# A change to a kernel

A Trainium2 kernel in raw Bass. Each change is traced through the code before it is run; then its result is given, and at the end why.

## The inputs

From the reference program:

~~~python
kernel_name = 'mk_flamingo_gated_d2_seqx_r8_b98d10'
~~~

The reference program's inputs, by name, type and shape:

~~~text
x: float32 [32, 128, 128]
ctx_1024: float32 [32, 128, 128]
g_xattn: float32 [2]
g_ffn: float32 [2]
L0_xattn_Wq: float32 [128, 128]
L0_xattn_bq: float32 [128]
L0_xattn_Wk: float32 [128, 128]
L0_xattn_bk: float32 [128]
L0_xattn_Wv: float32 [128, 128]
L0_xattn_bv: float32 [128]
L0_xattn_Wo: float32 [128, 128]
L0_xattn_bo: float32 [128]
L0_ffn_ln_scale: float32 [128]
L0_ffn_ln_bias: float32 [128]
L0_ffn_attn_w: float32 [128, 128]
L0_ffn_attn_b: float32 [128]
L0_ffn_gate_w: float32 [8, 128]
L0_ffn_w1: float32 [8, 128, 512]
L0_ffn_b1: float32 [8, 512]
L0_ffn_w2: float32 [8, 512, 128]
L0_ffn_b2: float32 [8, 128]
L0_ffn_next_w: float32 [128, 128]
L0_ffn_next_b: float32 [128]
L1_xattn_Wq: float32 [128, 1024]
L1_xattn_Wk: float32 [128, 1024]
L1_xattn_Wv: float32 [128, 1024]
L1_xattn_Wo: float32 [1024, 128]
L1_xattn_bo: float32 [128]
L1_ffn_router_w: float32 [8, 128]
L1_ffn_gate_w: float32 [8, 352, 128]
L1_ffn_up_w: float32 [8, 352, 128]
L1_ffn_down_w: float32 [8, 128, 352]
~~~

## The kernel

This version passes the check below. Parts that the changes do not touch are left out, as marked.

~~~python
from contextlib import ExitStack
import numpy as np
import concourse.bass as bass
from concourse import mybir
ALU = mybir.AluOpType
ACT = mybir.ActivationFunctionType
F32 = mybir.dt.float32
F16 = mybir.dt.float16
BF16 = mybir.dt.bfloat16
I32 = mybir.dt.int32
AX = mybir.AxisListType
P = 128
B = 32
# ... lines 14 to 20 left out
I1 = 352
CHUNKS = ((0, 128), (128, 128), (256, 96))
EPS = 1e-5
TILES = B + E - 1
AHEAD = 8
TILES_STEP = 3
LISTED = TILES + 2 * TILES_STEP
REGION = B * P + P
# ... lines 29 to 32 left out
SPLIT_STEP = SPLIT // (SPLIT_TO - SPLIT_FROM)
ROW = P + 4
def both_products(nc, out, pairs, start=True, stop=True):
    last = None
    for n, (lhsT, rhs) in enumerate(pairs):
        last = nc.tensor.matmul(out, lhsT, rhs, start=start and n == 0, stop=stop and n == len(pairs) - 1,
                                skip_group_check=True)
    return last
class Setup:
    pass
def prepare(nc, ctx, normed, raw, A, k):
    def sb(name, shape, dt=F32):
        return ctx.enter_context(nc.sbuf_tensor(name, shape, dt))
    k.x_sb = sb("x_sb", [P, B + AHEAD, ROW])
# ... lines 47 to 49 left out
    k.ident = sb("ident", [P, P])
# ... lines 51 to 69 left out
    k.w_hi = sb("w_hi", [P, SPLIT], F16)
    k.w_lo = sb("w_lo", [P, SPLIT], F16)
    gate, up, wqk = slice(0, E * I1), slice(E * I1, 2 * E * I1), slice(2 * E * I1, SPLIT)
    k.gate_hi, k.gate_lo = (t[:, gate].rearrange("p (e i) -> p e i", e=E) for t in (k.w_hi, k.w_lo))
    k.up_hi, k.up_lo = (t[:, up].rearrange("p (e i) -> p e i", e=E) for t in (k.w_hi, k.w_lo))
    k.wqk_hi, k.wqk_lo = (t[:, wqk].rearrange("p (w t n) -> p w t n", w=2, n=P) for t in (k.w_hi, k.w_lo))
    k.downT = sb("downT", [P, 3, E, P])
    k.routerT = sb("routerT", [P, E])
    k.tile_expert = sb("tile_expert", [1, TILES // TILES_STEP], I32)
    k.tile_row = sb("tile_row", [1, LISTED], I32)
    k.empty_row = sb("empty_row", [P, ROW])
    k.expert_rows = nc.dram_tensor("expert_rows", (E * REGION + (LISTED - B) * P, ROW), F32, kind="Internal").ap()
    k.rows_cleared = ctx.enter_context(nc.semaphore("rows_cleared"))
    k.x_landed = ctx.enter_context(nc.semaphore("x_landed"))
    k.ffn0_landed = ctx.enter_context(nc.semaphore("ffn0_landed"))
    k.norms = Norms(nc, normed, k)
    k.pick_strip = k.norms.xn[:, 1, 1].rearrange("p u n -> p (u n)").bitcast(BF16).rearrange("p (j n) -> p j n", j=4)
    k.w_raw = raw.enter_context(nc.sbuf_tensor("w_raw", [P, SPLIT], F32))
    k.wvT = raw.enter_context(nc.sbuf_tensor("wvT", [P, H // 2, P], F32))
# ... lines 89 to 94 stand in the diff
        def tb(name, shape, dt=F32):
            return tmp.enter_context(nc.sbuf_tensor(name, shape, dt))
        def sem(name):
            return tmp.enter_context(nc.semaphore(name))
        small = tb("small", [P, 6, P])
        numbers = tb("numbers", [P, B], I32)
        router = tb("router", [E, P])
        router_c = tb("router_c", [E, P])
        router_bn = tb("router_bn", [E, 8])
        banks = [tmp.enter_context(nc.psum_tensor(f"setup_bank{n}", [P, 512], F32)) for n in range(7)]
        names = "small_landed g_landed tg_ready zeroed const_ready moved_ready split_hi numbered centred".split()
        small_landed, g_landed, tg_ready, zeroed, const_ready, moved_ready, split_hi, numbered, centred = map(sem, names)
        with nc.Block() as block:
            @block.sync
            def _(sp):
                for g, name in enumerate(("g_xattn", "g_ffn")):
                    sp.dma_start(k.gates[:, 2 * g:2 * g + 2], on_all(A[name])).then_inc(g_landed, 16)
                for n, name in enumerate(("L0_xattn_Wq", "L0_xattn_Wk", "L0_xattn_Wv", "L0_xattn_Wo",
                                          "L0_ffn_attn_w", "L0_ffn_next_w")):
                    sp.dma_start(small[:, n, :], A[name]).then_inc(small_landed, 16)
                sp.dma_start(router[:, :], A["L1_ffn_router_w"]).then_inc(small_landed, 16)
                load_tokens(sp, A, k, 0, k.x_landed)
                for n, name in enumerate(("L0_xattn_bq", "L0_xattn_bk")):
                    sp.dma_start(k.bias0[:, n:n + 1], column(A[name])).then_inc(k.x_landed, 16)
                sp.dma_start(k.bv0[:, :], on_all(A["L0_xattn_bv"])).then_inc(k.x_landed, 16)
                for n, name in enumerate(("L0_xattn_bo", "L1_xattn_bo")):
                    sp.dma_start(k.bo[:, n, :], on_all(A[name])).then_inc(k.x_landed, 16)
                sp.wait_ge(zeroed, 8)
                sp.dma_start(k.expert_rows[E * REGION:, :].rearrange("(j p) w -> p j w", p=P),
                             k.empty_row[:, :].rearrange("p (a w) -> p a w", a=1).broadcast_to([P, LISTED - B, ROW])).then_inc(k.rows_cleared, 16)
            @block.gpsimd
            def _(pool):
# ... lines 127 to 149 left out
            def _(act):
# ... lines 151 to 153 left out
            def _(pe):
# ... lines 155 to 161 left out
            def _(dve):
# ... lines 163 to 193 left out
def keep_awake(nc, k, bank, count):
    for n in range(count):
        nc.tensor.matmul(bank[:, :], k.pick_half[:, 0, :], k.pick_half[:, 0:4, :].rearrange("p h n -> p (h n)"), start=True, stop=True)
# ... lines 197 to 200 left out
LOADS = 4
FIRST_LOADS = 16 * (2 + 5)
TOKEN_LOADS = 16 * 2 * (LOADS - 1)
def load_tokens(sp, A, k, n, landed):
    some = slice(n * (B // LOADS), (n + 1) * (B // LOADS))
    sp.dma_start(k.x_sb[:, some, 0:P], A["x"][some].rearrange("b t d -> t b d")).then_inc(landed, 16)
    sp.dma_start(k.ctx_sb[:, some, :], A["ctx_1024"][:, some]).then_inc(landed, 16)
def load_weights(nc, sp, A, k):
    ffn0 = 0
    at = 0
    for name, width in (("L1_ffn_gate_w", E * I1), ("L1_ffn_up_w", E * I1), ("L1_xattn_Wq", H * HD1), ("L1_xattn_Wk", H * HD1)):
        sp.dma_start(k.w_raw[:, at:at + width], A[name]).then_inc(k.split_landed, 16)
        at += width
    for t, name in ((k.wvT, "L1_xattn_Wv"), (k.wo1, "L1_xattn_Wo")):
        sp.dma_start(t[:, :, :], A[name].rearrange("(j p) n -> p j n", p=P)).then_inc(k.late_landed, 16)
    for n, name in enumerate(("L0_ffn_ln_scale", "L0_ffn_ln_bias", "L0_ffn_attn_b", "L0_ffn_next_b")):
        sp.dma_start(k.ffn_cols[:, n:n + 1], column(A[name])).then_inc(k.ffn0_landed, 16)
        ffn0 += 16
    sp.dma_start(k.w1[:, :, :], A["L0_ffn_w1"].rearrange("e d h -> d e h")).then_inc(k.ffn0_landed, 16)
    sp.dma_start(k.w2[:, :, :, :].rearrange("p e c n -> p (e c) n"),
                 A["L0_ffn_w2"].rearrange("e (c p) n -> p (e c) n", p=P)).then_inc(k.ffn0_landed, 16)
    with nc.allow_non_contiguous_dma(reason="small bias columns"):
        sp.dma_start(k.b1[:, :, :].rearrange("p e c -> p (e c)"),
# ... lines 224 to 237 stand in the diff
class Norms:
    def __init__(self, nc, ctx, k):
        def sb(name, shape):
            return ctx.enter_context(nc.sbuf_tensor("n_" + name, shape, F32))
        def sem(name):
            return ctx.enter_context(nc.semaphore("n_" + name))
        self.nc, self.k = nc, k
        self.carrier = sb("carrier", [P, 3])
        self.half = sb("half", [P, 2])
        self.bn = sb("bn", [P, 2, 2, 6])
        self.stats = sb("stats", [P, 2, 2, 2])
        self.var = sb("var", [P, 2, 2])
        self.rstd = sb("rstd", [P, 2, 2])
        self.xn = sb("xn", [P, 2, 2, 2, P])
        self.primed, self.bn_done, self.stats_ready, self.var_ready, self.rstd_ready, self.once_ready, self.twice_ready = map(
            sem, "primed bn_done stats_ready var_ready rstd_ready once_ready twice_ready".split())
    def x(self, n):
        return self.k.x_sb[:, bass.ds(n, 1), 0:P].rearrange("p a n -> p (a n)")
    def prime(self, dve):
        nc = self.nc
        nc.vector.memset(self.half[:, :], -0.5).then_inc(self.primed, 1)
        nc.vector.memset(self.carrier[:, 0:2], 0.0).then_inc(self.primed, 1)
        dve.wait_ge(self.primed, 2)
    def statistics(self, dve, g, w, s):
        nc = self.nc
        if s == 1:
            dve.wait_ge(self.once_ready, 2 * g + 2)
        for u in range(2):
            nc.vector.bn_stats(self.bn[:, s, u, :], self.xn[:, w, 0, u, :] if s else self.x(2 * g + u)).then_inc(self.bn_done, 1)
        alone(nc, dve, self.carrier, self.bn_done, 4 * g + 2 * s + 2)
        for u in range(2):
            nc.vector.bn_aggr(self.stats[:, s, u, :], self.bn[:, s, u, :]).then_inc(self.stats_ready, 1)
        dve.wait_ge(self.stats_ready, 4 * g + 2 * s + 2)
        nc.vector.tensor_scalar(self.var[:, s, :], self.stats[:, s, :, 1], EPS, None, ALU.add).then_inc(self.var_ready, 1)
# ... lines 272 to 274 left out
    def normalised(self, dve, g, w, s):
        dve.wait_ge(self.rstd_ready, 2 * g + s + 1)
        for u in range(2):
            self.nc.vector.tensor_scalar(self.xn[:, w, s, u, :], self.xn[:, w, 0, u, :] if s else self.x(2 * g + u),
                                         self.stats[:, s, u, 0:1], self.rstd[:, s, u:u + 1], ALU.subtract, ALU.mult)\
                .then_inc(self.twice_ready if s else self.once_ready, 1)
def prepare_second_layer(nc, k, norms):
    with ExitStack() as ctx:
        def sem(name):
            return ctx.enter_context(nc.semaphore("w_" + name))
# ... lines 285 to 290 left out
        with nc.Block() as block:
            @block.gpsimd
            def _(pool):
# ... lines 294 to 297 left out
            def _(pe):
                pe.wait_ge(k.late_landed, 16 * 2)
                for u in range(2):
                    for t in range(4):
                        for half in range(2):
                            some = slice(HD1 * half, HD1 * half + HD1)
# ... lines 304 to 307 left out
            def _(act):
# ... lines 309 to 312 left out
            def _(dve):
# ... lines 314 to 337 left out
def first_attention(nc, A, k):
    R = 4
    DEEP = 4
    FIRST, LAST = -5, B + 3
    LOOP = (1, 7)
    with ExitStack() as ctx:
        def sb(name, shape, dt=F32):
            return ctx.enter_context(nc.sbuf_tensor("l0_" + name, shape, dt))
        def sem(name):
            return ctx.enter_context(nc.semaphore("l0_" + name))
        carrier = sb("carrier", [P, 3])
        taker = sb("taker", [P, 2])
        bn = sb("bn", [P, 2, 6])
        stats = sb("stats", [P, 2, 2])
# ... lines 352 to 354 left out
        T_hi = sb("T_hi", [P, P], F16)
        T_lo = sb("T_lo", [P, P], F16)
# ... lines 357 to 368 left out
        front_bank, stack_bank, misc_bank, sum_bank = (
            ctx.enter_context(nc.psum_tensor(f"l0_{name}", [P, 512], F32)) for name in ("front", "stack_bank", "misc", "sum_bank"))
# ... lines 371 to 376 left out
        def row(t, n):
            return t[:, bass.ds(n, 1), 0:P].rearrange("p a n -> p (a n)")
        def every_step(engine, step):
            for n in range(FIRST, DEEP * LOOP[0]):
                step(n, n, lambda ahead, n=n: 0 <= n + ahead < B)
            with engine.Fori(*LOOP) as i:
                for s in range(DEEP):
                    step(DEEP * i + s, DEEP * LOOP[0] + s, lambda ahead: True)
            for n in range(DEEP * LOOP[1], LAST):
                step(n, n, lambda ahead, n=n: 0 <= n + ahead < B)
        with nc.Block() as block:
            @block.sync
            def _(sp):
# ... lines 390 to 396 left out
            def _(dve):
# ... lines 398 to 406 left out
                def statistics(n, s):
                    if s == B // LOADS:
                        dve.wait_ge(tokens_landed, TOKEN_LOADS)
                    if s >= 2:
                        dve.wait_ge(xn_ready, n - 1)
                    nc.vector.bn_stats(bn[:, s % 2, :], row(k.x_sb, n)).then_inc(bn_done, 1)
                    alone(nc, dve, carrier, bn_done, n + 1)
                    nc.vector.bn_aggr(stats[:, s % 2, :], bn[:, s % 2, :]).then_inc(stats_ready, 1)
                def transposed_lo(n):
                    dve.wait_ge(T_hi_ready, n + 1)
                    nc.vector.tensor_tensor(T_lo[:, :], front_bank[:, 0:P], T_hi[:, :], ALU.subtract).then_inc(T_lo_ready, 1)
# ... lines 418 to 480 left out
                def step(n, s, live):
                    if not live(5):
                        return
                    b, w = n + 5, (s + 5) % 2
                    pool.wait_ge(stats_ready, b + 1)
                    if s + 5 >= 2:
                        pool.wait_ge(T_moved, b - 1)
                    normalise(nc, pool, stats[:, w, :], row(k.x_sb, b), xn[:, w, 0, :], work[:, w, :], norm_step, 3 * b).then_inc(xn_ready, 1)
                    nc.gpsimd.tensor_copy(row(k.cT_hi, b), row(k.ctx_sb, b)).then_inc(cT_hi_ready, 1)
                    pool.wait_ge(cT_hi_ready, b + 1)
                    nc.gpsimd.tensor_tensor(row(k.cT_lo, b), row(k.ctx_sb, b), row(k.cT_hi, b), ALU.subtract).then_inc(cT_ready, 1)
                    pool.wait_ge(xn_ready, b + 1)
                    nc.gpsimd.tensor_tensor(taker[:, 1:2], taker[:, 0:1], taker[:, 0:1], ALU.add)
                    nc.gpsimd.tensor_tensor(row(k.x_sb, b), row(k.x_sb, b), bias_row[:, :], ALU.add).then_inc(bias_added, 1)
                def split(c):
                    some = bass.ds(c * SPLIT_STEP, SPLIT_STEP)
                    nc.gpsimd.tensor_copy(k.w_hi[:, some], k.w_raw[:, some]).then_inc(w_hi_ready, 1)
                    pool.wait_ge(w_hi_ready, c + 1)
                    nc.gpsimd.tensor_tensor(k.w_lo[:, some], k.w_raw[:, some], k.w_hi[:, some], ALU.subtract)
# ... lines 500 to 511 left out
                def transposed_hi(n):
                    act.wait_ge(T_moved, n + 1)
                    nc.scalar.activation(T_hi[:, :], front_bank[:, 0:P], ACT.Copy).then_inc(T_hi_ready, 1)
# ... lines 515 to 548 left out
                def transpose(n, s):
                    pe.wait_ge(xn_ready, n + 1)
                    if s >= 1:
                        pe.wait_ge(qk_lo_ready, 2 * n)
                    if s >= 4:
                        pe.wait_ge(V_ready, n - 3)
                    nc.tensor.transpose(front_bank[:, 0:P], xn[:, s % 2, 0, :], k.ident[:, :]).then_inc(T_moved, 1)
# ... lines 556 to 668 left out
def first_ffn(nc, A, k, norms):
    with ExitStack() as ctx:
        def sb(name, shape, dt=F32):
            return ctx.enter_context(nc.sbuf_tensor("f0_" + name, shape, dt))
# ... lines 673 to 677 left out
        hid = sb("hid", [P, H0, 2 * P])
        eoT = sb("eoT", [P, 2 * P])
        outT = sb("outT", [P, 2 * P])
        t_bank, attn_bank, *hid_bank, eo_bank, next_bank = (
            ctx.enter_context(nc.psum_tensor(f"f0_bank{n}", [P, 512], F32)) for n in range(8))
# ... lines 683 to 686 left out
        with nc.Block() as block:
            @block.sync
            def _(sp):
# ... lines 690 to 692 left out
            def _(dve):
# ... lines 694 to 730 left out
            def _(pool):
# ... lines 732 to 740 left out
            def _(act):
# ... lines 742 to 744 left out
                def hidden(g, e):
                    for c in range(H0):
                        act.wait_ge(hid_done, H0 * g + c + 1)
                        nc.scalar.activation(hid[:, c, :], hid_bank[c][:, 0:2 * P], ACT.Gelu, bias=k.b1[:, e, c:c + 1])\
                            .then_inc(hid_ready, 1)
# ... lines 750 to 759 left out
            def _(pe):
                pe.wait_ge(k.ffn0_landed, k.ffn0_total)
                def transpose(g, w):
                    pe.wait_ge(norms.twice_ready, 2 * g + 2)
                    for s in range(2):
                        for u in range(2):
                            last = nc.tensor.transpose(t_bank[:, (2 * s + u) * P:(2 * s + u + 1) * P], norms.xn[:, w, s, u, :], k.ident[:, :])
                    last.then_inc(T_moved, 1)
# ... lines 768 to 797 left out
def second_attention(nc, k):
    Q = 4
    with ExitStack() as ctx:
        def sb(name, shape, dt=F32):
            return ctx.enter_context(nc.sbuf_tensor("l1_" + name, shape, dt))
        def sem(name):
            return ctx.enter_context(nc.semaphore("l1_" + name))
        carrier = sb("carrier", [P, 3])
        taker = sb("taker", [P, 8])
        bn = sb("bn", [P, 2, 6])
        stats = sb("stats", [P, 2, 2])
# ... lines 809 to 811 left out
        T_hi = sb("T_hi", [P, P], F16)
        T_lo = sb("T_lo", [P, P], F16)
# ... lines 814 to 830 left out
        before = sb("before", [P, P], BF16)
# ... lines 832 to 852 left out
        a_bank, b_bank, pv_bank = (
            [ctx.enter_context(nc.psum_tensor(f"l1_{name}{n}", [P, 512], F32)) for n in range(2)]
            for name in ("a", "b", "pv"))
        names = ("primed bn_done stats_ready norm_step xn_ready bias_added T_moved T_hi_ready T_lo_ready qk_done qk_ready qk_hi_ready qk_lo_ready "
                 "z_done Z_ready scored max_ready maxT_moved maxT_ready shifted exp_done pv_done inv_ready "
                 "summed x_done consts ones_ready rowsT_moved rowsT_ready routed chosen chose ranked placing slots_ready scattered "
                 "tiling ends_ready").split()
        (primed, bn_done, stats_ready, norm_step, xn_ready, bias_added, T_moved, T_hi_ready, T_lo_ready, qk_done, qk_ready, qk_hi_ready, qk_lo_ready,
         z_done, Z_ready, scored, max_ready, maxT_moved, maxT_ready, shifted, exp_done, pv_done, inv_ready,
         summed, x_done, consts, ones_ready, rowsT_moved, rowsT_ready, routed, chosen, chose, ranked, placing, slots_ready, scattered,
         tiling, ends_ready) = map(sem, names)
        SIDE = 2 * (P + 1)
        HALVES = tuple(slice(HD1 * n, HD1 * n + HD1) for n in range(2))
        def row(t, n):
            return t[:, bass.ds(n, 1), 0:P].rearrange("p a n -> p (a n)")
        with nc.Block() as block:
# ... lines 869 to 877 stand in the diff
                    nc.vector.bn_stats(bn[:, w, :], row(k.x_sb, n)).then_inc(bn_done, 1)
                    alone(nc, dve, carrier, bn_done, n + 1)
                    nc.vector.bn_aggr(stats[:, w, :], bn[:, w, :]).then_inc(stats_ready, 1)
                nc.vector.memset(carrier[:, 0:2], 0.0).then_inc(primed, 1)
                nc.vector.memset(work[:, :, 2:3], -0.5).then_inc(primed, 1)
                nc.vector.memset(work[:, :, 3:4], EPS).then_inc(primed, 1)
                dve.wait_ge(primed, 3)
                statistics(0, 0)
                statistics(1, 1)
                nc.vector.memset(neg_max[:, :], 0.0).then_inc(primed, 1)
                nc.vector.memset(Z[:, :, :, P:P + 1], 1.0).then_inc(primed, 1)
                nc.vector.tensor_scalar(bias_row[:, :], k.bo[:, 1, :], k.tg[:, 1:2], None, ALU.mult).then_inc(primed, 1)
                nc.vector.memset(taker[:, :], 0.0).then_inc(summed, 4)
                dve.wait_ge(summed, 4)
                nc.vector.memset(qk[:, 0, 0, 0:1], 0.0).then_inc(qk_lo_ready, 4)
                nc.vector.memset(acc[:, :, :], 0.0).then_inc(x_done, 2)
                def transposed_lo(n):
                    dve.wait_ge(T_hi_ready, n + 1)
                    nc.vector.tensor_tensor(T_lo[:, :], tz_bank[:, 0:P], T_hi[:, :], ALU.subtract).then_inc(T_lo_ready, 1)
# ... lines 897 to 982 left out
                def step(n, u, route=None, first=False):
# ... lines 984 to 1048 left out
                done = [0]
# ... lines 1050 to 1081 left out
            def _(pool):
# ... lines 1083 to 1089 left out
                def bias(n, column):
# ... lines 1091 to 1139 left out
            def _(act):
                act.wait_ge(primed, 6)
                nc.scalar.activation(carrier[:, 2:3], carrier[:, 0:1], ACT.Exp).then_inc(exp_done, 4)
                def transposed_hi(n):
                    act.wait_ge(T_moved, n + 1)
                    nc.scalar.activation(T_hi[:, :], tz_bank[:, 0:P], ACT.Copy).then_inc(T_hi_ready, 1)
# ... lines 1146 to 1153 left out
                def exponentials(n, u, half):
                    act.wait_ge(shifted, 2 * n + u + 1)
                    at = 2 * Q * u + Q * half
                    nc.scalar.activation(probs[:, at:at + Q, :].rearrange("p h n -> p (h n)"), b_bank[half][:, :], ACT.Exp,
                                         scale=float(HD1) ** -0.5).then_inc(exp_done, 1)
# ... lines 1159 to 1171 left out
                with act.Fori(0, PAIRS) as i:
                    for u in range(2):
# ... lines 1174 to 1179 left out
                        exponentials(n, 0, 1)
                        z_out(f, w, 1)
                        projected_hi(f, w, 0, 1)
                        projected(f, 1, 1)
                        transposed_hi(f + 1)
                        projected_hi(f, w, 1, 1)
                        for half in range(2):
                            exponentials(n, 1, half)
                        z_out(f, w, 2)
# ... lines 1189 to 1194 stand in the diff
                def transpose(n, w, wait=True):
                    pe.wait_ge(xn_ready, n + 1)
                    if wait:
                        pe.wait_ge(Z_ready, Q * n - Q + 2)
                    nc.tensor.transpose(tz_bank[:, 0:P], xn[:, w, :], k.ident[:, :]).then_inc(T_moved, 1)
                def project(n, m, u, wait=True):
                    if u == 0:
                        pe.wait_ge(T_lo_ready, n + 1)
                    if wait:
                        pe.wait_ge(qk_ready, 4 * n + 2 * u + m)
                    hi, lo = ((row(k.cT_hi, n), row(k.cT_lo, n)) if m else (T_hi[:, :], T_lo[:, :]))
                    for t in range(Q):
                        w_hi, w_lo = (v[:, m, Q * u + t, :] for v in (k.wqk_hi, k.wqk_lo))
                        last = both_products(nc, qk_bank[:, t * P:t * P + P], [(w_hi, hi), (w_lo, hi), (w_hi, lo)])
                    last.then_inc(qk_done, 1)
                def project_context(n, w, q):
                    if q == 2:
                        pe.wait_ge(T_lo_ready, n + 2)
# ... lines 1213 to 1218 left out
                def score_by_query(n, w, u, wait=True):
# ... lines 1220 to 1222 left out
                    elif wait:
# ... lines 1224 to 1292 left out
                def step(n, u, route=None, first=False):
# ... lines 1294 to 1327 left out
                pe.wait_ge(exp_done, 4 * B + 4)
                keep_awake(nc, k, b_bank[0], 10)
                pe.wait_ge(x_done, B + 2)
# ... lines 1331 to 1334 left out
                keep_awake(nc, k, b_bank[0], 5)
                route_ranks(PAIRS - 1)
                keep_awake(nc, k, b_bank[0], 4)
                pe.wait_ge(slots_ready, PAIRS)
                keep_awake(nc, k, b_bank[0], 15)
                pe.wait_ge(ends_ready, 5)
                pe.wait_ge(scattered, 16 * B)
                keep_awake(nc, k, b_bank[0], 12)
def second_ffn(nc, k, out):
    U = TILES_STEP
    STEPS = TILES // U
    LOOP = 4
    rows = k.x_sb
    with ExitStack() as ctx:
        def sb(name, shape, dt=F32):
            return ctx.enter_context(nc.sbuf_tensor("f1_" + name, shape, dt))
# ... lines 1351 to 1356 stand in the diff
        var = sb("var", [P, 2, U])
        neg_mean = sb("neg_mean", [P, 2, U])
        half = sb("half", [P, U])
        rstd = sb("rstd", [P, 2, U])
        shift = sb("shift", [P, 2, U])
# ... lines 1362 to 1381 stand in the diff
            with engine.Fori(1, LOOP) as m:
                for s in (1, 2):
                    step(2 * m + s, m + s // 2, s % 2, lambda ahead: True)
            for i in range(2 * LOOP + 1, STEPS + 1):
                step(i, i // 2, i % 2, lambda ahead, i=i: 0 <= i + ahead < STEPS)
# ... lines 1387 to 1422 stand in the diff
                            dve.wait_ge(stored[p], 16 * U * half_i)
                        nc.vector.tensor_copy(token[:, p, :], rows[:, bass.ds(U * i, U), P]).then_inc(token_ready, 1)
                    dve.wait_ge(down_done, U * i + v + 1)
# ... lines 1426 to 1444 stand in the diff
                pool.wait_ge(primed, 2)
# ... lines 1446 to 1457 stand in the diff
                    pool.wait_ge(taker_ready, i + 1)
                    nc.gpsimd.tensor_tensor(taker[:, 1:2], taker[:, 0:1], taker[:, 0:1], ALU.add).then_inc(taker_ready, 1)
                    for v in range(U):
# ... lines 1461 to 1473 stand in the diff
            @block.scalar
# ... lines 1475 to 1504 stand in the diff
                def experts(i):
# ... lines 1506 to 1557 stand in the diff
        k = Setup()
        with ExitStack() as normed:
            with ExitStack() as raw:
                prepare(nc, ctx, normed, raw, A, k)
                first_attention(nc, A, k)
                prepare_second_layer(nc, k, k.norms)
            first_ffn(nc, A, k, k.norms)
        second_attention(nc, k)
        second_ffn(nc, k, out.rearrange("b t d -> (b t) d"))
_NAMES = ['x', 'ctx_1024', 'g_xattn', 'g_ffn', 'L0_xattn_Wq', 'L0_xattn_bq', 'L0_xattn_Wk', 'L0_xattn_bk', 'L0_xattn_Wv',
          'L0_xattn_bv', 'L0_xattn_Wo', 'L0_xattn_bo', 'L0_ffn_ln_scale', 'L0_ffn_ln_bias', 'L0_ffn_attn_w', 'L0_ffn_attn_b',
# ... lines 1569 to 1589 left out
~~~

## The check

Each version is built for the chip and then run in the instruction-level simulator with its race detector on. The run must end, and the outputs must be finite and agree with the reference within bounds. A version can fail by a data race, a semaphore race, a deadlock, NaN or inf, wrong values, a read of memory that it has not written, or a refusal by the build. The simulator fills memory that was never written with NaN and refuses most reads of bytes that still belong to an earlier tile.

## Change 1, to the kernel above

~~~diff
--- before.py
+++ after.py
@@ -89,6 +89,8 @@
     k.wo1 = raw.enter_context(nc.sbuf_tensor("wo1", [P, H // 2, P], F32))
     k.late_landed = ctx.enter_context(nc.semaphore("late_landed"))
     k.split_landed = ctx.enter_context(nc.semaphore("split_landed"))
+    k.first_rows = [ctx.enter_context(nc.semaphore("first_rows_" + name)) for name in ("0", "1", "2")]
+    k.second_rows = ctx.enter_context(nc.semaphore("second_rows"))
     k.rows_landed = [ctx.enter_context(nc.semaphore("rows_landed_" + name)) for name in ("even", "odd")]
     k.down_landed = ctx.enter_context(nc.semaphore("down_landed"))
     with ExitStack() as tmp:
@@ -224,14 +226,18 @@
                      A["L0_ffn_b1"].rearrange("e (c p) -> p (e c)", p=P)).then_inc(k.ffn0_landed, 16)
         sp.dma_start(k.b2[:, :], A["L0_ffn_b2"].rearrange("e p -> p e")).then_inc(k.ffn0_landed, 16)
     return ffn0 + 64
-def load_rows(nc, sp, k, i, p, half_i, wait=True):
-    _, starts = nc.values_load_multi_w_load_instructions(k.tile_row[0:1, bass.ds(TILES_STEP * i, TILES_STEP)], [mybir.EngineType.SP], min_val=0,
+def row_starts(nc, k, engine, i):
+    _, starts = nc.values_load_multi_w_load_instructions(k.tile_row[0:1, bass.ds(TILES_STEP * i, TILES_STEP)], [engine], min_val=0,
                                                          max_val=E * REGION + (LISTED - B - 1) * P)
-    if wait:
-        sp.wait_ge(k.rows_landed[p], 16 * TILES_STEP * half_i)
+    return starts
+def load_row(engine, k, n, start, landed):
+    engine.dma_start(k.x_sb[:, bass.ds(n, 1), :].rearrange("p a w -> p (a w)"), k.expert_rows[bass.ds(start, P), :]).then_inc(landed, 16)
+def load_rows(nc, sp, k, i, landed, before=None):
+    starts = row_starts(nc, k, mybir.EngineType.SP, i)
+    if before is not None:
+        sp.wait_ge(landed, 16 * TILES_STEP * before)
     for v in range(TILES_STEP):
-        sp.dma_start(k.x_sb[:, bass.ds(TILES_STEP * i + v, 1), :].rearrange("p a w -> p (a w)"),
-                     k.expert_rows[bass.ds(starts[v], P), :]).then_inc(k.rows_landed[p], 16)
+        load_row(sp, k, TILES_STEP * i + v, starts[v], landed)
 def alone(nc, dve, carrier, semaphore, value):
     dve.wait_ge(semaphore, value)
     nc.vector.tensor_copy(carrier[:, 1:2], carrier[:, 0:1])
@@ -869,9 +875,10 @@
             @block.sync
             def _(sp):
                 sp.wait_ge(ends_ready, 5)
+                starts = row_starts(nc, k, mybir.EngineType.SP, 0)
                 sp.wait_ge(scattered, 16 * B)
-                for i in range(2):
-                    load_rows(nc, sp, k, i, i, 0, wait=False)
+                for v in range(TILES_STEP):
+                    load_row(sp, k, v, starts[v], k.first_rows[v])
             @block.vector
             def _(dve):
                 def statistics(n, w):
@@ -1189,6 +1196,11 @@
                         projected(f + 1, 0, 0)
                         z_out(f, w, 3)
                         projected_hi(f + 1, u, 0, 0)
+                act.wait_ge(ends_ready, 5)
+                starts = row_starts(nc, k, mybir.EngineType.Activation, 1)
+                act.wait_ge(scattered, 16 * B)
+                for v in range(TILES_STEP):
+                    load_row(act, k, TILES_STEP + v, starts[v], k.second_rows)
             @block.tensor
             def _(pe):
                 pe.wait_ge(primed, 6)
@@ -1351,6 +1363,7 @@
         def sem(name):
             return ctx.enter_context(nc.semaphore("f1_" + name))
         WIDE = len(CHUNKS) * P
+        LAST = CHUNKS[-1][1]
         carrier = sb("carrier", [P, 3])
         bn = sb("bn", [P, U, 6])
         stats = sb("stats", [P, U, 2])
@@ -1362,20 +1375,24 @@
         hn = sb("hn", [P, U, P])
         T_hi = sb("T_hi", [P, 2, U * P], F16)
         T_lo = sb("T_lo", [P, 2, U * P], F16)
-        silu = sb("silu", [P, U, WIDE])
-        hidT = sb("hidT", [P, 2, U, WIDE])
+        silu = sb("silu", [P, 2, I1])
+        hid = sb("hid", [P, 2, I1])
+        hidT = sb("hidT", [P, 2, WIDE])
         result = sb("result", [P, 2, U, P])
         taker = sb("taker", [P, 2])
         token = sb("token", [P, 2, U], mybir.dt.uint32)
-        t_bank, out_bank, *bank = [ctx.enter_context(nc.psum_tensor(f"f1_bank{n}", [P, 512], F32)) for n in range(2 + 2 * U)]
-        gate_bank, up_bank = bank[:U], bank[U:]
+        t_bank, out_bank, *bank = [ctx.enter_context(nc.psum_tensor(f"f1_bank{n}", [P, 512], F32)) for n in range(8)]
+        gate_bank, up_bank, hT_bank = bank[0:2], bank[2:4], bank[4:6]
+        first_bank = (t_bank, *hT_bank)
         names = ("primed zeroed taker_ready bn_done stats_ready var_ready rstd_done rstd_ready hn_ready T_moved T_hi_ready T_lo_ready gate_done up_done "
-                 "silu_ready hid_ready down_done token_ready result_ready stored_even stored_odd").split()
+                 "silu_ready hid_ready hidT_moved hidT_ready down_done token_ready result_ready stored_even stored_odd").split()
         (primed, zeroed, taker_ready, bn_done, stats_ready, var_ready, rstd_done, rstd_ready, hn_ready, T_moved, T_hi_ready, T_lo_ready, gate_done, up_done,
-         silu_ready, hid_ready, down_done, token_ready, result_ready, stored_even, stored_odd) = map(sem, names)
+         silu_ready, hid_ready, hidT_moved, hidT_ready, down_done, token_ready, result_ready, stored_even, stored_odd) = map(sem, names)
         stored = (stored_even, stored_odd)
         def row(n):
             return rows[:, bass.ds(n, 1), 0:P].rearrange("p a n -> p (a n)")
+        def tile(v):
+            return slice(v * P, v * P + P)
         def every_step(engine, step):
             for i in range(3):
                 step(i, i // 2, i % 2, lambda ahead, i=i: 0 <= i + ahead < STEPS)
@@ -1387,36 +1404,54 @@
         with nc.Block() as block:
             @block.sync
             def _(sp):
-                with sp.Fori(1, STEPS // 2) as m:
+                load_rows(nc, sp, k, 2, k.rows_landed[0])
+                load_rows(nc, sp, k, 3, k.rows_landed[1])
+                with sp.Fori(2, STEPS // 2) as m:
                     for s in range(2):
-                        load_rows(nc, sp, k, 2 * m + s, s, m)
-                load_rows(nc, sp, k, STEPS - 1, 0, STEPS // 2)
+                        load_rows(nc, sp, k, 2 * m + s, k.rows_landed[s], m - 1)
+                load_rows(nc, sp, k, STEPS - 1, k.rows_landed[0], STEPS // 2 - 1)
             @block.vector
             def _(dve):
                 nc.vector.memset(carrier[:, 0:2], 0.0).then_inc(primed, 1)
                 nc.vector.memset(half[:, :], -0.5).then_inc(primed, 1)
-                for t in bank:
-                    nc.vector.memset(t[CHUNKS[2][1]:P, 2 * P:3 * P], 0.0).then_inc(zeroed, 1)
+                for t in hT_bank:
+                    nc.vector.memset(t[LAST:P, 2 * P:3 * P], 0.0).then_inc(zeroed, 1)
                 dve.wait_ge(primed, 2)
-                def statistics(i, half_i, p, wait=True):
-                    dve.wait_ge(k.rows_landed[p], 16 * U * (half_i + 1))
+                def landed(i, half_i, p):
+                    if isinstance(i, int) and i == 1:
+                        dve.wait_ge(k.second_rows, 16 * U)
+                    else:
+                        dve.wait_ge(k.rows_landed[p], 16 * U * half_i)
+                def summed(i):
                     for v in range(U):
                         nc.vector.bn_stats(bn[:, v, :], row(U * i + v)).then_inc(bn_done, 1)
+                def variances(i, p, wait=True):
                     alone(nc, dve, carrier, bn_done, U * i + U)
                     for v in range(U):
                         nc.vector.bn_aggr(stats[:, v, :], bn[:, v, :]).then_inc(stats_ready, 1)
                     dve.wait_ge(stats_ready, U * i + U)
                     if wait:
-                        dve.wait_ge(rstd_ready, i - 1)
-                    nc.vector.tensor_scalar(var[:, p, :], stats[:, :, 1], EPS, None, ALU.add).then_inc(var_ready, 1)
-                    nc.vector.tensor_scalar(neg_mean[:, p, :], stats[:, :, 0], -1.0, None, ALU.mult).then_inc(var_ready, 1)
+                        dve.wait_ge(rstd_ready, U * (i - 1))
+                    nc.vector.tensor_scalar(var[:, p, :], stats[:, :, 1], EPS, None, ALU.add).then_inc(var_ready, U)
+                    nc.vector.tensor_scalar(neg_mean[:, p, :], stats[:, :, 0], -1.0, None, ALU.mult).then_inc(var_ready, U)
+                def first_variance(v):
+                    dve.wait_ge(k.first_rows[v], 16)
+                    nc.vector.bn_stats(bn[:, v, :], row(v)).then_inc(bn_done, 1)
+                    alone(nc, dve, carrier, bn_done, v + 1)
+                    nc.vector.bn_aggr(stats[:, v, :], bn[:, v, :]).then_inc(stats_ready, 1)
+                    dve.wait_ge(stats_ready, v + 1)
+                    nc.vector.tensor_scalar(var[:, 0, v:v + 1], stats[:, v, 1:2], EPS, None, ALU.add).then_inc(var_ready, 1)
+                    nc.vector.tensor_scalar(neg_mean[:, 0, v:v + 1], stats[:, v, 0:1], -1.0, None, ALU.mult).then_inc(var_ready, 1)
                 def transposed_lo(i, p):
-                    dve.wait_ge(T_hi_ready, i + 1)
-                    nc.vector.tensor_tensor(T_lo[:, p, :], t_bank[:, 0:U * P], T_hi[:, p, :], ALU.subtract).then_inc(T_lo_ready, 1)
-                def hidden(i, v, p):
+                    dve.wait_ge(T_hi_ready, U * i + U)
+                    nc.vector.tensor_tensor(T_lo[:, p, :], t_bank[:, 0:U * P], T_hi[:, p, :], ALU.subtract).then_inc(T_lo_ready, U)
+                def first_lo(v):
+                    dve.wait_ge(T_hi_ready, v + 1)
+                    nc.vector.tensor_tensor(T_lo[:, 0, tile(v)], first_bank[v][:, 0:P], T_hi[:, 0, tile(v)], ALU.subtract).then_inc(T_lo_ready, 1)
+                def hidden(i, v, w):
                     dve.wait_ge(up_done, U * i + v + 1)
                     dve.wait_ge(silu_ready, U * i + v + 1)
-                    nc.vector.tensor_tensor(hidT[:, p, v, :], up_bank[v][:, 0:WIDE], silu[:, v, :], ALU.mult).then_inc(hid_ready, 1)
+                    nc.vector.tensor_tensor(hid[:, w, :], up_bank[w][:, 0:I1], silu[:, w, :], ALU.mult).then_inc(hid_ready, 1)
                 def results(i, v, half_i, p):
                     if v == 0:
                         if not isinstance(half_i, int) or half_i:
@@ -1426,19 +1461,31 @@
                     nc.vector.scalar_tensor_tensor(out=result[:, p, v, :], in0=out_bank[:, 0:P], scalar=k.tg[:, 3:4],
                                                    in1=row(U * i + v), op0=ALU.mult, op1=ALU.add).then_inc(result_ready, 1)
                 def step(i, half_i, p, live):
-                    if live(1):
-                        transposed_lo(i + 1, 1 - p)
+                    begins = isinstance(i, int) and i == 0
                     for v in range(U):
-                        if live(-1):
-                            results(i - 1, v, half_i - 1 + p, 1 - p)
                         if live(0):
-                            hidden(i, v, p)
-                        if v == 1 and live(3):
-                            statistics(i + 3, half_i + 1 + p, 1 - p)
-                statistics(0, 0, 0, wait=False)
-                statistics(1, 0, 1, wait=False)
-                transposed_lo(0, 0)
-                statistics(2, 1, 0)
+                            hidden(i, v, (p + v) % 2)
+                        if v == 0 and live(3):
+                            landed(i + 3, half_i + 1 + p, 1 - p)
+                            summed(i + 3)
+                        if v == (2 if begins else 1) and live(1):
+                            transposed_lo(i + 1, 1 - p)
+                        if v == 2 and live(3):
+                            variances(i + 3, 1 - p)
+                        if v < 2 and live(-1):
+                            results(i - 1, v + 1, half_i - 1 + p, 1 - p)
+                        if v == 2 and live(0):
+                            results(i, 0, half_i, p)
+                for v in range(U):
+                    first_variance(v)
+                for v in range(U):
+                    first_lo(v)
+                landed(1, 0, 1)
+                summed(1)
+                variances(1, 1, wait=False)
+                landed(2, 1, 0)
+                summed(2)
+                variances(2, 0)
                 every_step(dve, step)
             @block.gpsimd
             def _(pool):
@@ -1446,12 +1493,17 @@
                 nc.gpsimd.memset(taker[:, :], 0.0).then_inc(taker_ready, 1)
                 last_row = pool.to_reg(B * P - 1)
                 def deviation(i, p, wait=True):
-                    pool.wait_ge(var_ready, 2 * i + 2)
+                    pool.wait_ge(var_ready, 2 * U * (i + 1))
                     if wait:
                         pool.wait_ge(hn_ready, U * (i - 1))
-                    nc.gpsimd.tensor_tensor(rstd[:, p, :], var[:, p, :], half[:, :], ALU.pow).then_inc(rstd_done, 1)
-                    pool.wait_ge(rstd_done, i + 1)
-                    nc.gpsimd.tensor_tensor(shift[:, p, :], neg_mean[:, p, :], rstd[:, p, :], ALU.mult).then_inc(rstd_ready, 1)
+                    nc.gpsimd.tensor_tensor(rstd[:, p, :], var[:, p, :], half[:, :], ALU.pow).then_inc(rstd_done, U)
+                    pool.wait_ge(rstd_done, U * (i + 1))
+                    nc.gpsimd.tensor_tensor(shift[:, p, :], neg_mean[:, p, :], rstd[:, p, :], ALU.mult).then_inc(rstd_ready, U)
+                def first_deviation(v):
+                    pool.wait_ge(var_ready, 2 * v + 2)
+                    nc.gpsimd.tensor_tensor(rstd[:, 0, v:v + 1], var[:, 0, v:v + 1], half[:, v:v + 1], ALU.pow).then_inc(rstd_done, 1)
+                    pool.wait_ge(rstd_done, v + 1)
+                    nc.gpsimd.tensor_tensor(shift[:, 0, v:v + 1], neg_mean[:, 0, v:v + 1], rstd[:, 0, v:v + 1], ALU.mult).then_inc(rstd_ready, 1)
                 def scatter(i, p):
                     pool.wait_ge(token_ready, i + 1)
                     pool.wait_ge(result_ready, U * i + U)
@@ -1461,13 +1513,13 @@
                         nc.gpsimd.indirect_dma_start(out, bass.IndirectOffsetOnAxis(token[:, p, v:v + 1], 0), result[:, p, v, :], None,
                                                      bounds_check=last_row, oob_is_err=False).then_inc(stored[p], 16)
                 def step(i, half_i, p, live):
-                    if live(3):
-                        deviation(i + 3, 1 - p)
+                    if live(2):
+                        deviation(i + 2, p)
                     if live(-1):
                         scatter(i - 1, 1 - p)
-                deviation(0, 0, wait=False)
+                for v in range(U):
+                    first_deviation(v)
                 deviation(1, 1, wait=False)
-                deviation(2, 0)
                 every_step(pool, step)
                 for p in range(2):
                     pool.wait_ge(stored[p], 16 * U * ((STEPS + 1 - p) // 2))
@@ -1475,30 +1527,42 @@
             def _(act):
                 act.wait_ge(primed, 2)
                 nc.scalar.activation(carrier[:, 2:3], carrier[:, 0:1], ACT.Silu)
-                def normalised(i, p, wait=True):
-                    act.wait_ge(rstd_ready, i + 1)
-                    if wait:
-                        act.wait_ge(T_moved, i)
+                def normalised(i, v, p):
+                    act.wait_ge(rstd_ready, U * i + v + 1)
+                    nc.scalar.activation(hn[:, v, :], row(U * i + v), ACT.Identity, bias=shift[:, p, v:v + 1],
+                                         scale=rstd[:, p, v:v + 1]).then_inc(hn_ready, 1)
+                def transposed_hi(i, p):
+                    act.wait_ge(T_moved, U * i + U)
+                    nc.scalar.activation(T_hi[:, p, :], t_bank[:, 0:U * P], ACT.Copy).then_inc(T_hi_ready, U)
+                def first_hi(v):
+                    act.wait_ge(T_moved, v + 1)
+                    nc.scalar.activation(T_hi[:, 0, tile(v)], first_bank[v][:, 0:P], ACT.Copy).then_inc(T_hi_ready, 1)
+                def gated(i, v, w):
+                    act.wait_ge(gate_done, U * i + v + 1)
+                    nc.scalar.activation(silu[:, w, :], gate_bank[w][:, 0:I1], ACT.Silu).then_inc(silu_ready, 1)
+                def hidden_transposed(n, w):
+                    act.wait_ge(hidT_moved, n + 1)
+                    nc.scalar.activation(hidT[:, w, :], hT_bank[w][:, 0:WIDE], ACT.Copy).then_inc(hidT_ready, 1)
+                def step(i, half_i, p, live):
+                    begins = isinstance(i, int) and i == 0
                     for v in range(U):
-                        nc.scalar.activation(hn[:, v, :], row(U * i + v), ACT.Identity, bias=shift[:, p, v:v + 1],
-                                             scale=rstd[:, p, v:v + 1]).then_inc(hn_ready, 1)
-                def transposed_hi(i, p):
-                    act.wait_ge(T_moved, i + 1)
-                    nc.scalar.activation(T_hi[:, p, :], t_bank[:, 0:U * P], ACT.Copy).then_inc(T_hi_ready, 1)
-                def gated(i, v):
-                    act.wait_ge(gate_done, U * i + v + 1)
-                    nc.scalar.activation(silu[:, v, :], gate_bank[v][:, 0:WIDE], ACT.Silu).then_inc(silu_ready, 1)
-                def step(i, half_i, p, live):
-                    if live(1):
-                        transposed_hi(i + 1, 1 - p)
-                    if live(0):
-                        for v in range(U):
-                            if v == 2 and live(2):
-                                normalised(i + 2, p)
-                            gated(i, v)
-                normalised(0, 0, wait=False)
-                transposed_hi(0, 0)
-                normalised(1, 1)
+                        if live(0):
+                            gated(i, v, (p + v) % 2)
+                        if live(0) and not (begins and v == 0) or live(-1) and v == 0:
+                            hidden_transposed(U * i + v - 1, (p + v + 1) % 2)
+                        if v == (2 if begins else 0) and live(1):
+                            transposed_hi(i + 1, 1 - p)
+                        if v == 1 and live(2) and not begins:
+                            normalised(i + 2, 0, p)
+                        if v == 2 and live(2):
+                            for n in range(0 if begins else 1, U):
+                                normalised(i + 2, n, p)
+                for v in range(U):
+                    normalised(0, v, 0)
+                for v in range(U):
+                    first_hi(v)
+                for v in range(U):
+                    normalised(1, v, 1)
                 every_step(act, step)
             @block.tensor
             def _(pe):
@@ -1506,52 +1570,61 @@
                     packed = pe.value_load(k.tile_expert[0:1, bass.ds(i, 1)], min_val=0, max_val=E ** (2 * U) - 1)
                     values = [pe.snap((packed >> (3 * n)) & (E - 1)) for n in range(2 * U)]
                     return values[:U], values[U:]
-                def transpose(i, wait=True):
+                def transpose(i):
                     pe.wait_ge(hn_ready, U * i + U)
-                    if wait:
-                        pe.wait_ge(T_lo_ready, i)
                     for v in range(U):
                         last = nc.tensor.transpose(t_bank[:, v * P:v * P + P], hn[:, v, :], k.ident[:, :])
-                    last.then_inc(T_moved, 1)
-                def first_products(i, v, p, e, free=True):
-                    if v == 0:
-                        pe.wait_ge(T_lo_ready, i + 1)
-                    if free:
-                        pe.wait_ge(hid_ready, U * (i - 1) + v + 1)
+                    last.then_inc(T_moved, U)
+                def first_transpose(v):
+                    pe.wait_ge(hn_ready, v + 1)
+                    nc.tensor.transpose(first_bank[v][:, 0:P], hn[:, v, :], k.ident[:, :]).then_inc(T_moved, 1)
+                def first_products(i, v, p, e, need):
+                    if need:
+                        pe.wait_ge(T_lo_ready, U * i + need)
                     T = [t[:, p, v * P:v * P + P] for t in (T_hi, T_lo)]
+                    w = (p + v) % 2
                     for hi, lo, bank, done in ((k.gate_hi, k.gate_lo, gate_bank, gate_done), (k.up_hi, k.up_lo, up_bank, up_done)):
-                        for c, (c0, height) in enumerate(CHUNKS):
-                            w_hi, w_lo = (w[:, bass.ds(e, 1), c0:c0 + height].rearrange("p a n -> p (a n)") for w in (hi, lo))
-                            last = both_products(nc, bank[v][0:height, c * P:c * P + P], [(w_hi, T[0]), (w_hi, T[1]), (w_lo, T[0])])
-                        last.then_inc(done, 1)
-                def second_product(i, v, p, e, beside):
-                    if not beside:
-                        pe.wait_ge(hid_ready, U * i + v + 1)
-                    if not isinstance(i, int) or i or v:
-                        pe.wait_ge(result_ready, U * i + v)
+                        weights = [t[:, bass.ds(e, 1), :].rearrange("p a n -> p (a n)") for t in (hi, lo)]
+                        both_products(nc, bank[w][:, 0:I1], [(T[0], weights[0]), (T[0], weights[1]), (T[1], weights[0])]).then_inc(done, 1)
+                def transpose_hidden(n, w):
+                    pe.wait_ge(hid_ready, n + 1)
+                    for c, (c0, height) in enumerate(CHUNKS):
+                        last = nc.tensor.transpose(hT_bank[w][0:height, c * P:c * P + P], hid[:, w, c0:c0 + height], k.ident[:, :])
+                    last.then_inc(hidT_moved, 1)
+                def second_product(n, w, e):
+                    pe.wait_ge(hidT_ready, n + 1)
+                    if not isinstance(n, int) or n:
+                        pe.wait_ge(result_ready, n)
                     for c, (_, height) in enumerate(CHUNKS):
-                        last = nc.tensor.matmul(out_bank[:, 0:P], hidT[0:height, p, v, c * P:c * P + P],
+                        last = nc.tensor.matmul(out_bank[:, 0:P], hidT[0:height, w, c * P:c * P + P],
                                                 k.downT[0:height, c, bass.ds(e, 1), :].rearrange("p a n -> p (a n)"),
                                                 start=c == 0, stop=c == len(CHUNKS) - 1)
                     last.then_inc(down_done, 1)
                 def step(i, half_i, p, live):
-                    was, now = experts(i - 1) if live(-1) else (None, experts(0)[0])
-                    if live(1):
-                        transpose(i + 1)
+                    begins = isinstance(i, int) and i == 0
+                    was, now = (None, experts(0)[0]) if begins else experts(i - 1)
                     for v in range(U):
+                        n = U * i + v
                         if live(0):
-                            first_products(i, v, p, now[v], free=live(-1))
-                        if live(-1):
-                            second_product(i - 1, v, 1 - p, was[v], live(0))
+                            first_products(i, v, p, now[v], v + 1 if begins else U if v == 0 else 0)
+                        if live(0) and not (begins and v == 0) or live(-1) and v == 0:
+                            transpose_hidden(n - 1, (p + v + 1) % 2)
+                        if v == 0 and live(1) and not begins:
+                            transpose(i + 1)
+                        if v < 2 and live(-1):
+                            second_product(n - 2, (p + v) % 2, was[v + 1])
+                        if v == 2 and live(0):
+                            second_product(n - 2, (p + v) % 2, now[0])
+                        if v == 2 and begins:
+                            transpose(i + 1)
                 pe.wait_ge(k.down_landed, 16 * len(CHUNKS))
-                keep_awake(nc, k, out_bank, 6)
-                pe.wait_ge(k.rows_landed[0], 16 * U)
-                keep_awake(nc, k, out_bank, 5)
+                keep_awake(nc, k, out_bank, 4)
                 pe.wait_ge(var_ready, 2)
                 keep_awake(nc, k, out_bank, 5)
-                pe.wait_ge(zeroed, 2 * U)
-                transpose(0, wait=False)
-                keep_awake(nc, k, out_bank, 5)
+                pe.wait_ge(zeroed, 2)
+                for v in range(U):
+                    first_transpose(v)
+                    keep_awake(nc, k, out_bank, 1)
                 every_step(pe, step)
 def build(nc, A, out):
     with ExitStack() as ctx:
~~~

### Trace

1. The hunks in order.
   - Setup: new semaphores `first_rows[0..2]` and `second_rows`.
   - `load_rows`: split into `row_starts`, `load_row` and `load_rows(..., landed, before)`.
   - Second attention, sync: loads tiles 0..2, one semaphore each.
   - Second attention, scalar: loads tiles 3..5 onto `second_rows`.
   - `second_ffn` buffers: `silu` and `hid` [P,2,352], `hidT` [P,2,384]. Banks are t, out, gate x2, up x2, hT x2; `first_bank = (t_bank, *hT_bank)`.
   - Sync: loads 2 and 3, then a loop from m=2.
   - Vector: first-tile helpers, split statistics, new order in `step`.
   - Pool: deviation two steps ahead; counts scaled by U.
   - Scalar: per-tile normalise, `hidden_transposed`.
   - Tensor: token-major products, transposes of `hid`, `second_product` two tiles late.

2. Sizes. `(packed >> (3 * n)) & (E - 1)` gives E=8, so TILES=39 and STEPS=13, and x_sb has 40 rows. Steps run 0,1,2, then 3..8 in the loop (m=1..3), then 9..13. Tile n=3i+v has parity (p+v)%2, which is w everywhere.

3. Row loads. Loads 2 and 3 bring each `rows_landed` to 48. At m=2 the wait is 48, then load 4; at m=5 it is 192, then load 10 gives 240. The last call waits 48*(6-1)=240, and load 12 covers rows 36..38. Vector waits 48*half_i: i=2 gives 48, i=3 (half 1) 48, i=4 from step 1 has half 0+1+1=2, so 96. Each later load starts only after the full earlier count, so two DMAs never fill one count together. The Trainium skill's DMA page, "Why a DMA increments its semaphore by 16", warns of two DMAs in flight that fill one count. Tiles 3..5 share `second_rows`, but the only wait is 48, the full total.

4. Do the scalar-queue loads overwrite x_sb rows 3..5 too early, or read `tile_row` before it is written? The lines are `act.wait_ge(ends_ready, 5)` before the register read and `act.wait_ge(scattered, 16 * B)` before the DMAs, the same two conditions as the sync engine has. All 32 scatters have landed by then. The scalar engine may issue plain DMAs. Closed.

5. Statistics at the start. `first_variance(v)` waits `first_rows[v]` 16 and adds two to var_ready: 2, 4, 6. `first_deviation(v)` waits 2v+2. `variances(1)` adds 3+3, giving 12, and `deviation(1)` waits 2*3*2=12, so both increments are needed. `variances(2)` waits rstd_ready 3, after which var[:,0] and neg_mean[:,0] have been read. In a middle step, `variances(i+3)` waits 3(i+2), so deviation i+1 of the same parity is done. Is `bn` overwritten by `summed` while being read? The previous `variances` waited on stats_ready after its `bn_aggr`. Pool's `deviation(i+2)` waits hn_ready 3(i+1), so tiles of step i have used rstd and shift.

6. First transposes. hn_ready v+1 leads to T_moved v+1, T_hi_ready v+1 and T_lo_ready v+1. Each v has its own bank, so `first_hi(v+1)` and `first_lo(v)` never meet in a bank. `normalised(1, v, 1)` rewrites hn after `first_hi` has waited T_moved 3. When does PE reuse hT_bank[0], which is first_bank[1]? At tile 1, after `first_products` waited T_lo_ready 2. hT_bank[1] is reused at tile 2, after the wait for 3. Both are read out by then.

7. Could the first transposes spoil the zero fill? The fill is `t[LAST:P, 2 * P:3 * P]`, partitions 96..127, columns 256..383; the first transposes write columns 0..127. Later transposes of chunk 2 write partitions 0..95 only. `pe.wait_ge(zeroed, 2)` precedes all of them. The scalar read of 128 x 384 therefore finds written data everywhere: two chunks of height 128, one of 96, and zeros. has_written on quadrants does not matter either: the start of a transpose clears bits, not data.

8. Rotation of gate, up, silu and hid.
   - PE at slot n does `first_products(n)`, then `transpose_hidden(n-1)`, then `second_product(n-2)`.
   - Bank w at n was last read by `gated(n-2)` and `hidden(n-2)`. Slot n-1 ran `transpose_hidden(n-2)`, whose wait is hid_ready n-1. Both readers are finished.
   - silu[w] is written only after gate_done n+1, behind the same wait.
   - hid[w] is written after up_done n+1, issued after `transpose_hidden(n-2)` on PE. The Trainium skill's TensorE page says matmuls start and complete in program order, so that read has ended.

9. Rotation of hT_bank and hidT. `transpose_hidden(n-1)` overwrites what `hidden_transposed(n-3)` read. Slot n-1 ran `second_product(n-3)`, which waited hidT_ready n-2. `hidden_transposed(n)` overwrites hidT read by `second_product(n-2)`, which sits in slot n; hidT_moved n+1 comes from slot n+1. out_bank is guarded by `pe.wait_ge(result_ready, n)`.

10. t_bank and T. In step i>=1, `transpose(i+1)` follows `first_products`, which waited T_lo_ready 3i+3, so both readers of t_bank are done. T_hi of the other parity was last read by step i-1 products, ahead of this transpose on PE. `normalised(i+2, ...)` follows `transposed_hi(i+1)`, which waited T_moved. Step 0 puts both transpose and copy at v=2, in the same relative order.

11. Deadlock, step 0.
    - PE tile 0 needs T_lo 1, tile 1 T_lo 2, then hid_ready 1. Scalar gives silu 1 after `normalised(1)`, whose rstd_ready 4..6 comes from `deviation(1)`.
    - Scalar at v=1 waits hidT_moved 1, which PE gives in slot 1. PE slot 2 waits hid_ready 2 and hidT_ready 1, then hn_ready 6.
    - Scalar then gets T_moved 6 and rstd_ready 7..9 from `deviation(2)`: var_ready 18 is given before vector step 0, and hn_ready 3 is met.
    - Vector: T_hi_ready 6, rstd_ready 6, down_done 1. All are supplied.

12. Step 1. PE slot 3 waits T_lo 6, hid 3, hn 9, hidT 2, result 1. Vector v=0 waits down_done 2 from this slot. Slot 4 waits hid 4, hidT 3, result 2. Slot 5 waits hid 5, hidT 4, result 3; hidT 4 comes from scalar v=1, whose hidT_moved 4 was slot 4. No cycle appears. `results(2, 0)` waits stored[0] 48 from `scatter(0)` in pool step 1.

13. Final step 13, p=1: `transpose_hidden(38, 0)`, `second_product(37)` with was[1], `second_product(38)` with was[2]; scalar does `hidden_transposed(38)`; vector writes results (12,1) and (12,2). Tile 36 used now[0] in step 12. The totals of 39 match on the semaphores that count one per tile.

14. Arithmetic and legality. The product has lhsT = T [d, token] and rhs = weights [d, 352], out [token, 352] = 1408 bytes in one bank. The pairs are hi·hi, hi·lo and lo·hi, the same three terms. The transposes give [i, token], as `hidT` did before, so the down product is unchanged. Eight banks are used. SBUF shrinks: silu and hidT held 13824 bytes; silu, hid and hidT now hold 8704.

15. No fault was found. The riskiest new access is the reuse of hT_bank as `first_bank`, overwritten by `transpose_hidden(0)`; it is closed by `pe.wait_ge(T_lo_ready, U * i + need)` with need = v+1. The residual risk lies in left-out lines and register use. The forecast is a pass.

Verdict before the run: it passes the check (chance of passing: 88 in 100).

### Result

The version passed the check. It also gave the right result on a Trainium2 chip.

## Why change 1 passed

A near version failed with a data race:

~~~text
PsumBankConflict: PSUM bank conflict (core 0): Activation READ(f1_bank0) and the earlier PE WRITE(f1_bank0) both use PSUM bank 0, partitions 0-31, and nothing orders them: the earlier instruction is PE instruction #8762 and engine Activation is only synchronized with PE instructions through #8760.
Prior Instruction I-7905 :  PE Matmult wait:S[f1_hn_ready]>=2 out=[dt.float32@f1_bank0_set+128:[[512, 128], [1, 128]]] in=[dt.float32@ident_set:[[128, 128], [1, 128]], dt.float32@f1_hn_set+128:[[384, 128], [1, 128]]] start_tensor_calc=True stop_tensor_calc=True is_transpose=True tile_size=(128, 128) tile_position=(0, 0)  update:S[f1_T_moved]++1
[cut]
~~~

From that version to this one (the hunks that bear on the fault; 3 others are left out):

~~~diff
--- before.py
+++ after.py
@@ -1384,4 +1384,5 @@
         t_bank, out_bank, *bank = [ctx.enter_context(nc.psum_tensor(f"f1_bank{n}", [P, 512], F32)) for n in range(8)]
         gate_bank, up_bank, hT_bank = bank[0:2], bank[2:4], bank[4:6]
+        first_bank = (t_bank, *hT_bank)
         names = ("primed zeroed taker_ready bn_done stats_ready var_ready rstd_done rstd_ready hn_ready T_moved T_hi_ready T_lo_ready gate_done up_done "
                  "silu_ready hid_ready hidT_moved hidT_ready down_done token_ready result_ready stored_even stored_odd").split()
@@ -1444,8 +1443,10 @@
                     nc.vector.tensor_scalar(var[:, 0, v:v + 1], stats[:, v, 1:2], EPS, None, ALU.add).then_inc(var_ready, 1)
                     nc.vector.tensor_scalar(neg_mean[:, 0, v:v + 1], stats[:, v, 0:1], -1.0, None, ALU.mult).then_inc(var_ready, 1)
-                def transposed_lo(i, p, v=0, count=U):
-                    dve.wait_ge(T_hi_ready, U * i + v + count)
-                    nc.vector.tensor_tensor(T_lo[:, p, some(v, count)], t_bank[:, some(v, count)], T_hi[:, p, some(v, count)], ALU.subtract)\
-                        .then_inc(T_lo_ready, count)
+                def transposed_lo(i, p):
+                    dve.wait_ge(T_hi_ready, U * i + U)
+                    nc.vector.tensor_tensor(T_lo[:, p, :], t_bank[:, 0:U * P], T_hi[:, p, :], ALU.subtract).then_inc(T_lo_ready, U)
+                def first_lo(v):
+                    dve.wait_ge(T_hi_ready, v + 1)
+                    nc.vector.tensor_tensor(T_lo[:, 0, tile(v)], first_bank[v][:, 0:P], T_hi[:, 0, tile(v)], ALU.subtract).then_inc(T_lo_ready, 1)
                 def hidden(i, v, w):
                     dve.wait_ge(up_done, U * i + v + 1)
@@ -1479,5 +1480,5 @@
                     first_variance(v)
                 for v in range(U):
-                    transposed_lo(0, 0, v, 1)
+                    first_lo(v)
                 landed(1, 0, 1)
                 summed(1)
@@ -1531,7 +1532,10 @@
                     nc.scalar.activation(hn[:, v, :], row(U * i + v), ACT.Identity, bias=shift[:, p, v:v + 1],
                                          scale=rstd[:, p, v:v + 1]).then_inc(hn_ready, 1)
-                def transposed_hi(i, p, v=0, count=U):
-                    act.wait_ge(T_moved, U * i + v + count)
-                    nc.scalar.activation(T_hi[:, p, some(v, count)], t_bank[:, some(v, count)], ACT.Copy).then_inc(T_hi_ready, count)
+                def transposed_hi(i, p):
+                    act.wait_ge(T_moved, U * i + U)
+                    nc.scalar.activation(T_hi[:, p, :], t_bank[:, 0:U * P], ACT.Copy).then_inc(T_hi_ready, U)
+                def first_hi(v):
+                    act.wait_ge(T_moved, v + 1)
+                    nc.scalar.activation(T_hi[:, 0, tile(v)], first_bank[v][:, 0:P], ACT.Copy).then_inc(T_hi_ready, 1)
                 def gated(i, v, w):
                     act.wait_ge(gate_done, U * i + v + 1)
@@ -1557,9 +1561,8 @@
                     normalised(0, v, 0)
                 for v in range(U):
-                    transposed_hi(0, 0, v, 1)
-                act.wait_ge(T_moved, U)
+                    first_hi(v)
                 for v in range(U):
                     normalised(1, v, 1)
-                every_step(step)(act)
+                every_step(act, step)
             @block.tensor
             def _(pe):
@@ -1575,5 +1578,5 @@
                 def first_transpose(v):
                     pe.wait_ge(hn_ready, v + 1)
-                    nc.tensor.transpose(t_bank[:, v * P:v * P + P], hn[:, v, :], k.ident[:, :]).then_inc(T_moved, 1)
+                    nc.tensor.transpose(first_bank[v][:, 0:P], hn[:, v, :], k.ident[:, :]).then_inc(T_moved, 1)
                 def first_products(i, v, p, e, need):
                     if need:
@@ -1619,9 +1622,9 @@
                 pe.wait_ge(var_ready, 2)
                 keep_awake(nc, k, out_bank, 5)
+                pe.wait_ge(zeroed, 2)
                 for v in range(U):
                     first_transpose(v)
                     keep_awake(nc, k, out_bank, 1)
-                pe.wait_ge(zeroed, 2)
-                every_step(step)(pe)
+                every_step(pe, step)
 def build(nc, A, out):
     with ExitStack() as ctx:
~~~

The easiest place to break is the start, where three tiles are transposed one by one while the other engines already copy them out. `first_bank = (t_bank, *hT_bank)` gives each tile its own PSUM bank. PE may therefore write tile v+1 while `first_hi(v)` and `first_lo(v)` read tile v, and Activation and Vector do not meet in a bank either.

The near version wrote all three into `t_bank[:, v * P:v * P + P]`. Its message names PE's transpose with `wait:S[f1_hn_ready]>=2` and output at offset 128, which is tile 1, against an Activation read of `f1_bank0` synchronized only through PE #8760. That read is very likely the copy of tile 0, released by T_moved 1 while PE #8762 writes other columns of the bank. Disjoint columns do not help: the Trainium skill's PSUM page has collisions by bank and 32-partition quadrant, and the message states the same for partitions 0-31.

Borrowing the `hT_bank` pair is safe because `first_products(i, v, p, now[v], v + 1 if begins else ...)` makes PE wait for T_lo_ready 2 before `transpose_hidden(0)` and 3 before `transpose_hidden(1)`. `pe.wait_ge(zeroed, 2)` now precedes the first transposes, so the memsets of those banks are ordered too.

The trace in hindsight. Step 6 decided it: one bank for each first tile, and reuse of the borrowed banks only after T_lo_ready 2 and 3. Step 7 closed the zero fill. One sentence of step 3 is false as worded: "two DMAs never fill one count together". The three row DMAs of one load share `rows_landed[p]` and fill its 48 together; this is safe because every wait is for the full total of whole loads, and each later load starts only after the full earlier count. The recount agrees: 48, 192 and 240 for the row loads, var_ready 6, 12 and 18, slots 0 to 38, and 13824 against 8704 bytes. Step 6 says what the separate banks separate for Activation and Vector, but leaves PE's next transpose, the near version's pair, to the words "Each v has its own bank". E=8 in step 2 is inferred, since its line is left out; the producers of `ends_ready` and `scattered` in step 4 are left out as well. The pass settles the doubts about left-out lines and register use for this run.

To carry over. When a whole-bank handoff is split into per-tile handoffs, check that no tile's PSUM bank is still being written while another engine reads an earlier tile, even in other columns, and that each borrowed bank has a wait on its last reader before reuse.
